# A change to a kernel

A Trainium2 kernel in raw Bass. Each change is traced through the code before it is run; then its result is given, and at the end why.

## The inputs

The reference program's inputs, by name, type and shape:

~~~text
x: float32 [50000, 256]
src: int32 [75000]
dst: int32 [75000]
L0_gnn_W1: float32 [256, 256]
L0_gnn_b1: float32 [256]
L0_gnn_W2: float32 [256, 256]
L0_gnn_b2: float32 [256]
L0_gnn_a: float32 [1]
L1_gnn_W_s: float32 [256, 8, 32]
L1_gnn_b_s: float32 [8, 32]
L1_gnn_W_r: float32 [256, 8, 32]
L1_gnn_b_r: float32 [8, 32]
L1_gnn_a_w: float32 [32]
L1_gnn_a_b: float32 [1]
L2_gnn_W: float32 [256, 128]
L2_gnn_att_src: float32 [4, 32]
L2_gnn_att_dst: float32 [4, 32]
L2_gnn_bias: float32 [128]
L2_gnn_Wp: float32 [128, 256]
L2_gnn_bp: float32 [256]
L3_gnn_W: float32 [256, 256]
L3_gnn_att_src: float32 [4, 64]
L3_gnn_att_dst: float32 [4, 64]
L3_gnn_bias: float32 [256]
~~~

## The kernel

This version passes the check below. Parts that the changes do not touch are left out, as marked.

~~~python
from contextlib import ExitStack
import numpy as np
import concourse.bass as bass
from concourse import mybir
P = 128
F32 = mybir.dt.float32
I32 = mybir.dt.int32
U8 = mybir.dt.uint8
ALU = mybir.AluOpType
ACT = mybir.ActivationFunctionType
AX = mybir.AxisListType
FAR = float(2 ** 20)
BIG = 1.0e30
EPS = 1e-5
K = 4
ROWS = K * P
LINKS = P - 1
FEAT = 256
WIDE = 268
HOPS = 4
BATCH = 10
class Layer:
    def __init__(self, heads, cols, width, row, loops):
        self.heads, self.cols, self.width, self.row, self.loops = heads, cols, width, row, loops
        self.ext = heads * (cols + 1)
        self.flat = heads * cols
class Ring:
    def __init__(self, size, first, stop):
        self.size, self.first, self.stop = size, first, stop
    def slot(self, q):
        return (q - self.first) % self.size
    def before(self, q):
        return q - self.size if q - self.size >= self.first else None
    def ends(self, first, stop):
        return range(max(first, stop - self.size), stop)
class Plan:
    HOP = 0.12
    BANKS = {"ring": 6}
    def __init__(self):
        self.parts, self.kinds = {}, set()
    def add(self, part, length, after=(), rank=0.0, landing=0.0, bank=None, emptied=()):
        assert part not in self.parts, part
        self.parts[part] = (length, [a for a in after if a], rank, landing, bank, list(emptied))
        self.kinds.add(part[:2])
# ... lines 45 to 112 left out
    def add(part, length, after=(), h=None, **more):
        e, name, d = part
        name_ = name if h is None else f"{name}{h}"
        after = list(after) + [ready, (e, name_, d - 1)]
        plan.add((e, name_, d), length, after, rank=1.0e6 + d + late[name], **more)
# ... lines 118 to 156 left out
def rings(ng):
    b, stop = 3 * ng, 7 * ng
    both = {"got": Ring(4, 0, stop), "own": Ring(3, 0, stop), "s8": Ring(2, 0, stop), "sf": Ring(4, 0, stop), "res": Ring(3, 0, stop)}
    small = both | {"tab": Ring(2, ng, 2 * ng), "rec": Ring(2, 0, ng)}
    large = both | {"tab": Ring(2, b, stop), "rec": Ring(2, b, stop), "xo": Ring(2, b, stop), "xl": Ring(1, b, stop), "z": Ring(3, b, b + ng)}
    return small, large
def schedule(nd, ng, raw):
# ... lines 164 to 167 left out
    def ring(name, q):
        return (small if q < 3 * ng else large)[name].before(q)
# ... lines 170 to 197 left out
    def emptied(q, bank):
        p, i = divmod(q, ng)
        if q < 0:
            return None
        return ("V", f"sum{bank}", q) if p < 3 else ("V", f"x1a{bank}", q) if p == 3 else ("V", f"agg{2 + bank}", q)
    def put(part, length, after=(), **more):
        add(part, length, after, rank=float(part[2]), **more)
    def gone(q, pass_parts):
        return [(e, n, q) for e, n in pass_parts[q // ng]] if q is not None else []
    for p in range(7):
# ... lines 208 to 216 left out
        for i in range(ng):
            q = p * ng + i
            s = start if i == 0 else []
            def here(*names):
                return [(n[0], n[1:], q) for n in names]
            def prior(*names):
                return [(n[0], n[1:], q - 1) for n in names] if i else []
# ... lines 224 to 327 left out
            if p >= HOPS:
# ... lines 329 to 338 left out
                    put(("V", "zl", q), 1.35, here("Szq0", "Szq1"))
                    put(("T", "lgt", q), 1.8, here("Vzl"), bank="ring", emptied=here("Slgt"))
                    put(("S", "lgt", q), 0.6, here("Tlgt") + early("T", "spr"))
                else:
                    put(("V", "sl", q), 0.7, here("Yown") + early("V", "spr") + early("T", "frs") * (j >= ng + 2))
                    put(("T", "frs", q), 1.0, here("Vsl", "Ssel"), bank="ring", emptied=here("Vfrs"))
                    put(("V", "frs", q), 0.16, here("Tfrs") + early("V", "logit") * (j >= ng + 2))
                    put(("V", "logit", q), 0.8, here("Vfrs", "Ggather") + early("T", "scan") * (j >= ng + 2) + early("V", "spr"))
                    put(("T", "scan", q), 0.6, here("Vlogit"), bank="ring", emptied=here("Vscan"))
                put(("V", "scan", q), 1.4, here("Slgt" if p == HOPS else "Tscan", "Yopn") + early("T", "max") + early("V", "scan", 1))
                put(("T", "max", q), 0.45, here("Vscan"), bank="ring", emptied=here("Vmax"))
                put(("V", "max", q), 0.65 if p == HOPS else 0.35, here("Tmax") + early("T", "spr") + early("V", "spr"))
                put(("T", "spr", q), 1.8 if p == HOPS else 1.0, here("Vmax", "Sselm"), bank="ring", emptied=here("Vspr"))
                put(("V", "spr", q), 0.75, here("Tspr", "Vmax") + early("S", "exp"))
                put(("S", "exp", q), 0.3, here("Vspr") + early("V", "merge"))
                put(("V", "vals", q), {4: 2.0, 5: 0.8, 6: 1.45}[p], here("Sexp", "Ggather"))
                me = "Gmine" if p == HOPS else "Vmine"
                put((me[0], "mine", q), 3.1 if p == HOPS else 1.3 if p == 6 else 0.75, here("Sexp", "Yown"))
                put(("V", "lead", q), 0.45, here("Vvals") + early("V", "agg3", 1))
                for k in range(K):
                    bank_ = [("V", f"agg{k - 2}", q)] if k >= 2 else [("V", f"agg{k + 2}", q - 1)] if j else [("V", "x1a0", q - 1), ("V", "x1a1", q - 1)]
                    put(("T", f"agg{k}", q), 0.6, here("Vlead" if k == 0 else f"Vagg{k - 1}", "Ssel") + bank_)
                    put(("V", f"agg{k}", q), 0.78 if p != 5 else 0.5, here(f"Tagg{k}", me))
                free_ = room if p != 5 else ([("T", "tz", q - 2)] if i >= 2 else [])
                put(("V", "merge", q), {4: 3.2, 5: 1.0, 6: 2.1}[p], here("Vagg3") + ([("S", "sqv", q - 2)] if p == 4 else []) + free_ + (here("Yxo") if p == 4 else []) + early("V", "merge", 1))
            if p == 6:
                put(("S", "sqr", q), 2.4, here("Vmerge") + [("V", "sn", q - 2)] * (i >= 2))
                put(("V", "sn", q), 0.2, here("Ssqr") + [("V", "u", q - 2)] * (i >= 2))
                put(("G", "rn", q), 1.05, here("Vsn"))
                put(("V", "u", q), 2.3, here("Grn", "Yxo") + [("S", "sqv", q - 2)] * (i >= 2))
                put(("S", "sqv", q), 2.1, here("Vu") + [("V", "sv", q - 2)] * (i >= 2))
                put(("V", "sv", q), 0.2, here("Ssqv") + [("V", "sh", q - 2)] * (i >= 2))
                put(("G", "rs", q), 1.05, here("Vsv") + [("S", "norm", q - 2)] * (i >= 2))
                put(("V", "sh", q), 0.2, here("Grs"))
                put(("S", "norm", q), 2.1, here("Vsh"))
                over = [("Y", "dst", d) for d in range(max(0, nd - 3), nd)] if i == 0 else [("G", "out", q - 1)]
                put(("G", "out", q), 5.2, here("Snorm") + over, landing=2.5)
        if p == 0:
            for b in range(ng // BATCH):
                add(("V", "ends", b), 4.0, [("G", "end", q) for q in range(BATCH * b, BATCH * (b + 1))], rank=BATCH * b + 45.0)
        if 3 <= p < 6:
            stored = [("Y", "tst", q) for q in large["tab"].ends(p * ng, p * ng + ng)] + [("Y", "xst", q) for q in large["res"].ends(p * ng, p * ng + ng)]
            if p == 3:
                stored += [("Y", "rst", q) for q in large["rec"].ends(p * ng, p * ng + ng)]
            add(("G", "patch", p + 1), 5.2, stored, landing=2.5)
            add(("Y", "patch", p + 1), 0.5, [("G", "patch", p + 1)], landing=4.0)
    return plan.run()
def build_program(nc, a, out):
# ... lines 387 to 391 left out
    ng = -(-links // (LINKS * K))
# ... lines 393 to 397 left out
    layers = {4: Layer(heads1, cols1, heads1 * (cols1 + 1), heads1 * cols1, 1),
              5: Layer(heads2, cols2, heads2 * (cols2 + 3), heads2 * (cols2 + 3), 2),
              6: Layer(heads3, cols3, heads3 * (cols3 + 3), heads3 * (cols3 + 3), 2)}
# ... lines 401 to 412 left out
    V, S, G, T, D = nc.vector, nc.scalar, nc.gpsimd, nc.tensor, nc.sync
    def dram(name, shape, dt=F32):
        return nc.dram_tensor(name, shape, dt, kind="Internal").ap()
# ... lines 416 to 430 left out
    with ctx:
        def sb(name, shape, dt=F32):
            return ctx.enter_context(nc.sbuf_tensor(name, shape, dt))
        sems = {}
        def at(name):
            if name not in sems:
                sems[name] = ctx.enter_context(nc.semaphore("s_" + name))
            return sems[name]
        psum = ctx.enter_context(nc.psum_tensor("psum", [P, 4096], F32))
        def bank(b, count=1):
            return psum[:, b * 512:(b + count) * 512]
        def slot_rows(t, i):
            return t[i * ROWS:(i + 1) * ROWS, :].rearrange("(p k) f -> p k f", k=K)
        def node_rows(t, d):
            base = min(d * ROWS, n - ROWS)
            return t[base:base + ROWS, :].rearrange("(p k) f -> p k f", k=K)
        def spread_row(v, m):
            return v.rearrange("(o m) -> o m", o=1).to_broadcast([P, m])
        ident = sb("ident", [P, P])
# ... lines 450 to 509 left out
        src_i = first.enter_context(nc.sbuf_tensor("src_i", [P, K, ng], I32))
        dst_i = first.enter_context(nc.sbuf_tensor("dst_i", [P, K, ng], I32))
        dstc = first.enter_context(nc.sbuf_tensor("dstc", [P, K, ng], F32))
        qi = first.enter_context(nc.sbuf_tensor("qi", [P, 2, nt], I32))
        with ExitStack() as tmp:
            def tb(name, shape, dt=F32):
                return tmp.enter_context(nc.sbuf_tensor(name, shape, dt))
# ... lines 517 to 637 left out
        def ring_of(name, q):
            return (small if q < stop_a else large)[name]
        def values(name, amounts):
            total, value = {}, {}
            for q in every:
                if q // ng in amounts:
                    slot = ring_of(name, q).slot(q)
                    total[slot] = total.get(slot, 0) + 16 * amounts[q // ng]
                    value[q] = total[slot]
            return value
# ... lines 648 to 658 left out
        def landed(kind, name, q, value):
            return at(f"l_{kind}{ring_of(name, q).slot(q)}"), value[q]
        def got_landed(q):
            return landed("got", "got", q, got_v)
        def own_landed(q):
            return landed("ownx" if q < ng else "own", "own", q, own_v)
        def s8_landed(q):
            return landed("s8st" if q < ng else "s8", "s8", q, s8_v)
        def xo_landed(q):
            return landed("xo", "xo", q, xo_v)
        def rec_landed(q):
            return landed("rec", "rec", q, rec_v)
        def recst_landed(q):
            return landed("recst", "rec", q, recst_v)
        def res_landed(q):
            return landed("sent", "res", q, sent_v) if q // ng == 6 else landed("res", "res", q, res_v)
        def tab_landed(q):
            return landed("tab", "tab", q, tab_v)
        def xd_landed(q):
            return landed("xd", "own", q, xd_v)
        def opn_landed(q):
            return at(f"l_opn{q % 2}"), opn_v[q]
        def all_landed(eng, transfer, ring, p):
            for q in ring.ends(p * ng, p * ng + ng):
                eng.wait_ge(*transfer(q))
        def hop_carries(p, i, k):
            return p * (nt - 1) + K * i + k
        def bank_of(name, q):
            return bank(ring_banks[fill_no[name, q] % 6])
        def filled_bank(eng, name, q):
            eng.wait_ge(at("t_fill"), fill_no[name, q] + 1)
            return bank_of(name, q)
        def free_bank(eng, name, q):
            no = fill_no[name, q]
            if no >= 6:
                eng.wait_ge(at(fills[no - 6][0]), fills[no - 6][1])
            return bank_of(name, q)
        def got_of(q):
            return got[:, ring_of("got", q).slot(q)]
        def own_of(q):
            return own[:, ring_of("own", q).slot(q)]
        def res_of(q):
            return res[:, ring_of("res", q).slot(q)]
        def sf_of(q):
            return sf[:, ring_of("sf", q).slot(q)]
        def s8_of(q):
            return s8[:, ring_of("s8", q).slot(q)]
        def tab_of(q):
            return tab[:, ring_of("tab", q).slot(q)]
        def rec_of(q):
            return rec[:, large["rec"].slot(q)]
        def z_of(q):
            slot = large["z"].slot(q)
            return z[:, slot, 0:K * FEAT] if slot < 2 else sm[:].rearrange("p t m -> p (t m)")
        def xo_of(q):
            return xo[:, large["xo"].slot(q)]
        def by_chunk(t, width):
            return t[:, 0:K * width].rearrange("p (k w) -> p k w", k=K)
        def heads_of(v, g):
            return v[:, :, 0:g.ext].rearrange("p k (h c) -> p k h c", c=g.cols + 1)
        def over(v, m):
            return v.unsqueeze(1).to_broadcast([P, m, v.shape[1]])
        ln_no = {3: 0, 4: 1, 6: 2}
        def ln_of(q):
            return ln_no[q // ng] * ng + q % ng
        def split(part):
            name, q = part
            return name, int(name[-1]) if name[-1].isdigit() else 0, q
# ... lines 727 to 762 left out
        def tensor_turn(eng, name):
            if name == "turna":
                eng.wait_ge(at("e_seg"), 1)
                T.transpose(bank(4)[0:1, 0:ng], seg[:, K - 1, P - 1:P], ident[0:ng, 0:ng]).then_inc(at("e_pe"), 1)
            else:
                eng.wait_ge(at("e_row"), 1)
                T.transpose(bank(3)[0:ng, 0:1], seg_row[:, 0:ng], ident[0:1, 0:1]).then_inc(at("e_pe"), 1)
        def tensor_rows(eng):
            eng.wait_ge(at("r_rows"), 1)
            for f in range(6):
                if f >= 2:
                    eng.wait_ge(at("r_cols"), f - 1)
                for k in range(K):
                    i = T.transpose(bank(3 + f % 2)[:, k * ng:(k + 1) * ng], row_f[f][:, k, :], ident[0:ng, 0:ng])
                i.then_inc(at("r_pe"), 1)
        def turn_rows(eng, name, q, c, src):
            o = free_bank(eng, name, q)
            for k in range(K):
                i = T.transpose(o[:, k * P:(k + 1) * P], src[:, k, c * P:(c + 1) * P], ident[:])
            i.then_inc(at("t_fill"), 1)
        def half_product(eng, name, q, h, rows_t, w, width=FEAT):
            o = free_bank(eng, name, q)
            for k in (2 * h, 2 * h + 1):
                here = o[:, (k % 2) * width:(k % 2 + 1) * width]
                for c in range(2):
                    i = T.matmul(here, rows_t[:, c, k * P:(k + 1) * P], w[:, c, :], start=(c == 0), stop=(c == 1))
            i.then_inc(at("t_fill"), 1)
        def chunk_product(eng, name, q, k, rows_t, w, width):
            o = free_bank(eng, name, q)[:, 0:width]
            for c in range(2):
                m = T.matmul(o, rows_t[:, c, k * P:(k + 1) * P], w[:, c, :], start=(c == 0), stop=(c == 1))
            m.then_inc(at("t_fill"), 1)
        def first_product(eng, name, q, f, rows_t):
            o = free_bank(eng, name, q)
            for c in range(2):
                i = T.matmul(o, w1[:, c, f * P:(f + 1) * P], rows_t[:, c, :], start=(c == 0), stop=(c == 1))
            i.then_inc(at("t_fill"), 1)
# ... lines 800 to 838 left out
        def hop_bank_free(eng, q, h):
            if q < 0:
                return
            if q < stop_a:
                eng.wait_ge(at("l_sum"), 2 * q + h + 1)
            else:
                eng.wait_ge(at("l_x1a"), 2 * (q - stop_a) + h + 1)
        def tensor_link(eng, part):
            name, h, q = split(part)
            p, i = divmod(q, ng)
            if name[:3] == "hop":
# ... lines 850 to 862 left out
                if k % 2 == 0 and (i or k):
                    eng.wait_ge(at("l_carry"), hop_carries(p, i, k))
                T.matmul(o, sf_of(q)[:, k * P:(k + 1) * P], got_of(q)[:, k * FEAT:(k + 1) * FEAT], start=(p < 3), stop=True).then_inc(at("l_agg"), 1)
            elif name[:3] == "up0":
                eng.wait_ge(at("l_mean"), 2 * q + 2)
# ... lines 868 to 898 left out
        def scanned(eng, q):
            if q // ng == HOPS:
                eng.wait_ge(at("g_sc"), q % ng + 1)
            else:
                eng.wait_ge(at("v_out"), ev_no["scan", q])
        def tensor_gat(eng, name, h, q):
# ... lines 905 to 941 left out
            elif name == "max":
                scanned(eng, q)
                o = free_bank(eng, name, q)
                for k in range(K):
                    m = T.transpose(o[:, k * g.heads:(k + 1) * g.heads], fmax[0:g.heads, par, k * P:(k + 1) * P], ident[0:g.heads, 0:g.heads])
                m.then_inc(at("t_fill"), 1)
            elif name == "spr":
                eng.wait_ge(at("v_out"), ev_no["max", q])
                eng.wait_ge(at("l_sm"), j + 1)
                o = free_bank(eng, name, q)
                w = 2 * g.heads if p == HOPS else g.heads
                for k in range(K):
                    if p == HOPS:
                        T.matmul(o[:, k * w:(k + 1) * w], sm[:, par, k * P:(k + 1) * P], by_chunk(rec_of(q), recv_w)[:, k, recv_w - w:recv_w], start=True, stop=False)
                        m = T.matmul(o[:, k * w:(k + 1) * w], lgt[0:g.heads, par, k * P:(k + 1) * P], ident[0:g.heads, 0:w], start=False, stop=True)
                    else:
                        m = T.matmul(o[:, k * w:(k + 1) * w], sm[:, par, k * P:(k + 1) * P], fm[:, par, k * w:(k + 1) * w], start=True, stop=True)
                m.then_inc(at("t_fill"), 1)
            elif name[:3] == "agg":
                k = h
                eng.wait_ge(at("g_v"), K * j + k + 1)
                if K * j + k >= 2:
                    eng.wait_ge(at("g_num"), K * j + k - 1)
                else:
                    eng.wait_ge(at("l_x1a"), 2 * ng)
                T.matmul(bank(3 + k % 2)[:, 0:g.ext], sf_[:, k * P:(k + 1) * P], got_of(q)[:, k * g.width:k * g.width + g.ext],
                         start=True, stop=True).then_inc(at("l_agg"), 1)
            elif name == "tz":
                eng.wait_ge(at("g_o"), j + 1)
                turn_rows(eng, name, q, 0, z[:, par, 0:K * P].rearrange("p (k f) -> p k f", k=K))
            elif name[:2] == "wp":
                eng.wait_ge(at("s_out"), ev_no["tz", q])
                o = free_bank(eng, name, q)
                for k in (2 * h, 2 * h + 1):
                    here = o[:, (k % 2) * FEAT:(k % 2 + 1) * FEAT]
                    m = T.matmul(here, zt[:, k * P:(k + 1) * P], wp[:], start=True, stop=True)
                m.then_inc(at("t_fill"), 1)
        def tensor_program(eng):
            for part in order["T"]:
                if part[0] == "prep":
                    tensor_prep(eng)
                elif part[0] in ("turna", "turnb"):
                    tensor_turn(eng, part[0])
                elif part[0] == "rows2":
                    tensor_rows(eng)
                elif part[0] in dense_names:
                    tensor_dense(eng, part)
                else:
                    tensor_link(eng, part)
        def turned(eng, name, q, dst):
            S.copy(dst, filled_bank(eng, name, q)[:, 0:dst.shape[1]]).then_inc(at("s_out"), 1)
        def squares_free(eng, name, d):
            if (name, d) in sq_before:
                sem, value = sq_done[sq_before[name, d]]
                eng.wait_ge(at(sem), value)
        def square_sums(eng, name, d, src, acc, scale, shift=None):
            squares_free(eng, name, d)
            for k in range(K):
                bias = shift[:, k:k + 1] if shift is not None else 0.0
                i = S.activation(squares[:, k, :], src[:, k, :], ACT.Square, bias=bias, scale=scale, accum_out=acc[:, k:k + 1])
            i.then_inc(at("d_sq"), 1)
        def scalar_dense(eng, part):
# ... lines 1004 to 1009 left out
            elif name[:2] == "rx":
                o = filled_bank(eng, f"w1{h}", d)
                if d >= 2:
                    eng.wait_ge(at("d_yw"), 2 * (d - 1))
                S.activation(h_t[:, d % 2, h, :], o, ACT.Relu, bias=nb1[:, h:h + 1], scale=-1.0).then_inc(at("d_r"), 1)
            elif name[:2] == "nr":
                eng.wait_ge(at("v_out"), ev_no[f"ux{h}", d])
                eng.wait_ge(at("t_fill"), max(fill_no["w20", d], fill_no["w21", d]) + 1)
                S.activation(h_t[:, d % 2, h, :], y1t[:, d % 2, h, :], ACT.Relu, bias=nb2[:, h:h + 1], scale=-1.0).then_inc(at("d_nr"), 1)
            elif name[:3] == "t3t":
                if d >= 1:
# ... lines 1021 to 1061 left out
        def room_in_res(eng, q):
            b = ring_of("res", q).before(q)
            if b is None:
                return
            p = b // ng
            if p == 1:
                eng.wait_ge(at("t_fill"), fill_no["up01", b] + 1)
            else:
                eng.wait_ge(*res_landed(b))
            if p in (3, 4, 5):
                eng.wait_ge(at("t_fill"), fill_no["tp1", b] + 1)
        def room_in_tab(eng, q):
            b = ring_of("tab", q).before(q)
            if b is not None:
                eng.wait_ge(*tab_landed(b))
                if b // ng == 3:
                    eng.wait_ge(at("l_za"), b % ng + 1)
        def scalar_link(eng, part):
# ... lines 1080 to 1082 left out
            if name == "sel":
                b = ring_of("sf", q).before(q)
                if b is not None:
                    eng.wait_ge(at("l_agg"), K * b + K)
                if p == 0:
                    eng.wait_ge(at("l_s8m"), i + 1)
# ... lines 1089 to 1104 left out
            elif name[:3] == "hop":
                to = q + (h == K - 1)
                eng.wait_ge(at("l_agg"), K * q + h + 1)
                eng.wait_ge(*got_landed(to))
                c = (h + 1) % K
                S.copy(got_of(to)[0:1, c * FEAT:(c + 1) * FEAT], bank(3 + h // 2)[0:1, (h % 2) * FEAT:(h % 2 + 1) * FEAT]).then_inc(at("l_carry"), 1)
            elif name[:4] == "mean":
                eng.wait_ge(at("l_sum"), 2 * q + h + 1)
# ... lines 1113 to 1120 left out
            elif name[:3] == "up1":
                o = filled_bank(eng, name, q)
                if i:
                    eng.wait_ge(at("v_out"), ev_no[name, q - 1])
                S.activation(nr_a[:, h, :], o, ACT.Relu, bias=nb1[:, h:h + 1], scale=-1.0).then_inc(at("l_r"), 1)
            elif name == "x1a":
                eng.wait_ge(at("l_x1a"), 2 * i + 2)
                b = large["z"].before(q)
                if b is not None:
                    eng.wait_ge(at("l_es"), b % ng + 1)
                S.activation(z_of(q), res_of(q).rearrange("p k f -> p (k f)"), ACT.Relu, scale=-1.0).then_inc(at("l_nr"), 1)
            elif name[:2] == "zq":
                o = filled_bank(eng, name, q)
# ... lines 1134 to 1172 left out
                m.then_inc(at("s_out"), 1)
            elif name == "tz":
                if i:
                    eng.wait_ge(at("t_fill"), max(fill_no["wp0", q - 1], fill_no["wp1", q - 1]) + 1)
                turned(eng, name, q, zt[:, :])
            elif name == "exp":
                j = q - HOPS * ng
                hk = K * layers[p].heads
                eng.wait_ge(at("g_d"), j + 1)
                if j >= 2:
                    eng.wait_ge(at("g_o"), j - 1)
                S.activation(pp[:, par, :, 0:hk], dd[:, par, :, 0:hk], ACT.Exp).then_inc(at("g_p"), 1)
            elif name == "sq":
                for c in range(2):
                    eng.wait_ge(at("v_out"), ev_no[f"wp{c}", q])
                if i >= 2:
                    eng.wait_ge(at("g_sq"), i - 1)
                    eng.wait_ge(at("g_ss"), i - 1)
                for k in range(K):
                    m = S.activation(rec[:, par, k * FEAT:(k + 1) * FEAT], res_of(q)[:, k, :], ACT.Square, scale=1.0 / 16, accum_out=l_ss[:, par, 0, k:k + 1])
                m.then_inc(at("g_sq"), 1)
            elif name == "sqr":
                eng.wait_ge(at("g_o"), q - HOPS * ng + 1)
                eng.wait_ge(at("g_sq"), ng)
                eng.wait_ge(at("g_ss"), ng)
                if i >= 2:
                    eng.wait_ge(at("g_sqn"), i - 1)
                    eng.wait_ge(at("g_sn"), i - 1)
                for k in range(K):
                    m = S.activation(rec[:, par, k * FEAT:(k + 1) * FEAT], res_of(q)[:, k, :], ACT.Square, accum_out=l_ss[:, par, 0, k:k + 1])
                m.then_inc(at("g_sqn"), 1)
            elif name == "sqv":
                if p == 6:
                    eng.wait_ge(at("g_u"), i + 1)
                else:
                    eng.wait_ge(at("l_nm"), ln_of(q) + 1)
                if ln_of(q) >= 2:
                    eng.wait_ge(at("g_sv"), ln_of(q) - 1)
                square_sums(eng, name, q, res_of(q), l_sv[:, par, 2], 1.0 / 16, l_sv[:, par, 1])
        taken_by = {3: ("r0", "r1", "tab0", "tab1"), 4: ("tab0", "tab1"), 5: ("tab0", "tab1", "tab2", "tab3")}
        def scalar_program(eng):
            eng.preload_act_table_set("natural_log_exp_and_others")
            for part in order["S"]:
                if part[0] in dense_names:
                    scalar_dense(eng, part)
                else:
                    scalar_link(eng, part)
        def vector_prep(eng):
            count = [0]
            def done(ins):
                count[0] += 1
                ins.then_inc(at("w_v"), 1)
                eng.wait_ge(at("w_v"), count[0])
            def centred(t, m):
                V.tensor_reduce(mean_w[:, 0:m], t, AX.X, ALU.add).then_inc(at("w_v"), 1)
                count[0] += 1
                eng.wait_ge(at("w_v"), count[0])
                done(V.tensor_scalar(mean_w[:, 0:m], mean_w[:, 0:m], 1.0 / FEAT, None, ALU.mult))
                done(V.tensor_tensor(t, t, mean_w[:, 0:m].unsqueeze(2).to_broadcast([P, m, FEAT]), ALU.subtract))
# ... lines 1232 to 1313 left out
            def done(ins):
                count[0] += 1
                ins.then_inc(at("e_v"), 1)
                eng.wait_ge(at("e_v"), count[0])
# ... lines 1318 to 1404 left out
            def done(ins):
                count[0] += 1
                ins.then_inc(at("r_v"), 1)
                eng.wait_ge(at("r_v"), count[0])
# ... lines 1409 to 1473 left out
        def vector_ends(eng, b):
            count = [vector_rows.count]
            def done(ins):
                count[0] += 1
                ins.then_inc(at("r_v"), 1)
                eng.wait_ge(at("r_v"), count[0])
            m = K * BATCH
            eng.wait_ge(at(f"l_end{b % 2}"), 16 * m * (b // 2 + 1))
            slot_of(eng, done, ends[:, m * b:m * (b + 1)], m, P,
                    end_i[:, :, BATCH * b:BATCH * (b + 1)].rearrange("p k g -> p g k"))
            V.memset(qf[:, 0, 0:1], 0.0).then_inc(at("l_ends"), 1)
            vector_rows.count = count[0]
# ... lines 1486 to 1611 left out
        def vector_shift(eng, q):
            par, no = q % 2, ln_of(q)
            eng.wait_ge(at("l_rs"), no + 1)
            if no >= 2:
                eng.wait_ge(at("l_ln"), no - 1)
            V.scalar_tensor_tensor(l_mo[:, par, 7, :], l_sv[:, par, 1, :], 16.0, l_mo[:, par, 6, :], ALU.mult, ALU.mult).then_inc(at("l_sh"), 1)
        def add_rows(eng, q, sem, value):
            par = q % 2
            if ln_of(q) >= 2:
                eng.wait_ge(at("d_sq"), sq_done["sqv", q - 2][1])
                eng.wait_ge(at("l_nm"), ln_of(q) - 1)
            for k in range(K):
                m = V.scalar_tensor_tensor(res_of(q)[:, k, :], res_of(q)[:, k, :], 0.0, xo_of(q)[:, k, :], ALU.add, ALU.add, accum_out=l_sv[:, par, 0, k:k + 1])
            m.then_inc(sem, 1)
            eng.wait_ge(sem, value)
            V.tensor_scalar(l_sv[:, par, 1, :], l_sv[:, par, 0, :], -1.0 / (16 * FEAT), None, ALU.mult).then_inc(at("l_nm"), 1)
        def vector_link(eng, part):
# ... lines 1629 to 1640 left out
            elif name[:3] == "sum":
                eng.wait_ge(at("l_agg"), K * q + 2 * h + 2)
                if (i, h) != (ng - 1, 1):
                    eng.wait_ge(at("l_carry"), hop_carries(p, i, 2 * h + 2))
                eng.wait_ge(*own_landed(q))
                room_in_res(eng, q)
                V.tensor_tensor(res_of(q)[:, two, :], bank(3 + h).rearrange("p (k f) -> p k f", k=2), by_chunk(own_of(q), FEAT)[:, two, :], ALU.add).then_inc(at("l_sum"), 1)
            elif name[:3] == "up1":
                eng.wait_ge(at("l_r"), 2 * i + h + 1)
# ... lines 1650 to 1657 left out
            elif name[:3] == "x1a" and name != "x1a":
                eng.wait_ge(*xo_landed(q))
                eng.wait_ge(at("l_agg"), K * q + 2 * h + 2)
                if (i, h) != (ng - 1, 1):
                    eng.wait_ge(at("l_carry"), hop_carries(p, i, 2 * h + 2))
# ... lines 1663 to 1673 left out
            elif name == "sv":
                eng.wait_ge(at("d_sq"), sq_done["sqv", q][1])
                if ln_of(q) >= 2:
                    eng.wait_ge(at("l_sh"), ln_of(q) - 1)
# ... lines 1678 to 1680 left out
            elif name in ("r0", "r1"):
# ... lines 1682 to 1684 left out
                o = filled_bank(eng, name, q)
                V.tensor_tensor(by_chunk(rec_of(q), recv_w)[:, two, 0:FEAT], o.rearrange("p (k f) -> p k f", k=2), over(br[:], 2), ALU.add).then_inc(at("v_out"), 1)
            elif name[:3] == "tab":
                room_in_tab(eng, q)
                V.tensor_tensor(by_chunk(tab_of(q), g3.width)[:, h], filled_bank(eng, name, q)[:, 0:g3.width], t3b[:], ALU.add).then_inc(at("v_out"), 1)
            elif name == "ez":
                eng.wait_ge(at("v_out"), ev_no["r1", q])
                eng.wait_ge(at("v_out"), ev_no["r0", q])
                eng.wait_ge(at("s_out"), ev_no["tab1", q])
                eng.wait_ge(at("l_w"), i + 1)
                V.tensor_tensor(by_chunk(z_of(q), FEAT), by_chunk(tab_of(q), FEAT), by_chunk(rec_of(q), recv_w)[:, :, 0:FEAT], ALU.add).then_inc(at("l_za"), 1)
                eng.wait_ge(at("l_za"), i + 1)
                zf = z_of(q)
# ... lines 1698 to 1706 left out
        def split_heads(v, g):
            return v[:, :, 0:g.flat].rearrange("p k (h c) -> p k h c", c=g.cols)
        def carry_row(got_f, q, k, row):
            g = layers[q // ng]
            weight = pp[0:1, q % 2, 0, k * g.heads:(k + 1) * g.heads]
            if q // ng == HOPS:
                V.tensor_tensor(split_heads(got_f, g)[0:1, k], row[:, 0:g.flat].rearrange("p (h c) -> p h c", h=g.heads),
                                weight.unsqueeze(2).to_broadcast([1, g.heads, g.cols]), ALU.mult)
                return V.tensor_tensor(got_f[0:1, k, g.flat:g.ext], row[:, g.flat:g.ext], weight, ALU.mult)
            return V.tensor_tensor(heads_of(got_f, g)[0:1, k], row.rearrange("p (h c) -> p h c", h=g.heads),
                                   weight.unsqueeze(2).to_broadcast([1, g.heads, g.cols + 1]), ALU.mult)
        def vector_gat(eng, name, h, q):
# ... lines 1719 to 1724 left out
            def by(t):
                return t.rearrange("p (k h) -> p k h", k=K)
# ... lines 1727 to 1785 left out
            elif name == "max" and p == HOPS:
# ... lines 1787 to 1796 left out
                V.tensor_tensor(by(dd[:, par, 1, 0:hk]), es, by(e), ALU.subtract)
                V.scalar_tensor_tensor(by_chunk(rec_of(q), recv_w)[:, :, FEAT - g.heads:FEAT], by(e), -1.0, last, ALU.mult, ALU.mult).then_inc(at("v_out"), 1)
            elif name == "spr" and p == HOPS:
                eng.wait_ge(at("v_out"), ev_no["max", q])
# ... lines 1801 to 1826 left out
            elif name == "vals" and p == HOPS:
                eng.wait_ge(at("g_p"), j + 1)
                c4, weight = split_heads(got_f, g), by(pp[:, par, 0, 0:hk])
                V.tensor_tensor(c4, c4, weight.unsqueeze(3).to_broadcast([P, K, g.heads, g.cols]), ALU.mult)
                V.tensor_copy(got_f[:, :, g.flat:g.ext], weight).then_inc(at("g_vv"), 1)
            elif name == "vals":
                eng.wait_ge(at("g_p"), j + 1)
# ... lines 1834 to 1836 left out
            elif name == "mine":
                eng.wait_ge(at("g_p"), j + 1)
                if g.loops > 1:
                    eng.wait_ge(at("g_lp"), j - ng + 1)
                eng.wait_ge(*own_landed(q))
                V.tensor_tensor(own_e, own_e, by(pp[:, par, 1, 0:hk]).unsqueeze(3).to_broadcast([P, K, g.heads, g.cols + 1]), ALU.mult).then_inc(at("g_w"), 1)
            elif name == "lead":
                eng.wait_ge(at("g_vv"), j + 1)
                if j:
                    eng.wait_ge(at("g_cr"), j)
                carry_row(got_f, q, 0, carry[:, 1 - par, 0:g.ext]).then_inc(at("g_v"), 1)
            elif name[:3] == "agg":
                k = h
                eng.wait_ge(at("l_agg"), K * q + k + 1)
                row = bank(3 + k % 2)[0:1, 0:g.ext]
                if k < K - 1:
                    carry_row(got_f, q, k + 1, row).then_inc(at("g_v"), 1)
                else:
                    if j >= 2:
                        eng.wait_ge(at("g_v"), K * (j - 1) + 1)
                    V.tensor_copy(carry[:, par, 0:g.ext], row).then_inc(at("g_cr"), 1)
                eng.wait_ge(at("g_w"), j + 1)
                V.tensor_tensor(own_f[:, k, 0:g.ext], bank(3 + k % 2)[:, 0:g.ext], own_f[:, k, 0:g.ext], ALU.add).then_inc(at("g_num"), 1)
            elif name == "merge":
                eng.wait_ge(at("g_num"), K * (j + 1))
                sums, total = (split_heads(own_f, g), own_f[:, :, g.flat:g.ext]) if p == HOPS else (own_e[:, :, :, 0:g.cols], own_e[:, :, :, g.cols])
                V.tensor_scalar(by(den[:, par, 0, 0:hk]), total, 1e-16 if p == 5 else 0.0, 1e-3, ALU.add, ALU.max).then_inc(at("g_da"), 1)
                eng.wait_ge(at("g_da"), j + 1)
                if j:
                    eng.wait_ge(at("g_o"), j)
                V.reciprocal(den[:, par, 1, 0:hk], den[:, par, 0, 0:hk]).then_inc(at("g_den"), 1)
                eng.wait_ge(at("g_den"), j + 1)
                if p == 5:
                    if i >= 2:
                        eng.wait_ge(at("t_fill"), fill_no["tz", q - 2] + 1)
                    o = z[:, par, 0:K * P].rearrange("p (k h c) -> p k h c", k=K, h=g.heads)
                else:
                    room_in_res(eng, q)
                    o = res_of(q).rearrange("p k (h c) -> p k h c", h=g.heads)
                inverse = by(den[:, par, 1, 0:hk]).unsqueeze(3).to_broadcast([P, K, g.heads, g.cols])
                if p == 6:
                    for k in range(K):
                        m = V.scalar_tensor_tensor(o[:, k], sums[:, k], 0.0, inverse[:, k], ALU.max, ALU.mult)
                    m.then_inc(at("g_o"), 1)
                else:
                    V.tensor_tensor(o, sums, inverse, ALU.mult).then_inc(at("g_o"), 1)
                eng.wait_ge(at("g_o"), j + 1)
                if p == HOPS:
                    eng.wait_ge(*xo_landed(q))
                    add_rows(eng, q, at("g_t"), i + 1)
            elif name[:2] == "wp":
                room_in_res(eng, q)
                eng.wait_ge(*xo_landed(q))
                o = filled_bank(eng, name, q)
                V.tensor_tensor(res_of(q)[:, two, :], o.rearrange("p (k f) -> p k f", k=2), xo_of(q)[:, two, :], ALU.add).then_inc(at("v_out"), 1)
            elif name == "ss":
                eng.wait_ge(at("g_sq"), i + 1)
                if i >= 2:
                    eng.wait_ge(at("g_rs"), i - 1)
                V.tensor_scalar(l_ss[:, par, 1, :], l_ss[:, par, 0, :], EPS, None, ALU.add).then_inc(at("g_ss"), 1)
            elif name == "sn":
                eng.wait_ge(at("g_sqn"), i + 1)
                if i >= 2:
                    eng.wait_ge(at("g_u"), i - 1)
                V.tensor_scalar(l_ss[:, par, 1, :], l_ss[:, par, 0, :], 1e-24, None, ALU.max).then_inc(at("g_sn"), 1)
            elif name == "u":
                eng.wait_ge(at("g_rn"), i + 1)
                eng.wait_ge(*xo_landed(q))
                if i >= 2:
                    eng.wait_ge(at("d_sq"), sq_done["sqv", q - 2][1])
                for k in range(K):
                    m = V.scalar_tensor_tensor(res_of(q)[:, k, :], res_of(q)[:, k, :], l_ss[:, par, 2, k:k + 1], xo_of(q)[:, k, :], ALU.mult, ALU.add,
# ... lines 1909 to 1926 left out
        def gpsimd_prep(eng):
            eng.memset(dst_x[:], -int(FAR)).then_inc(at("e_pad"), 1)
            eng.memset(src_x[:], 0).then_inc(at("e_pad"), 1)
            eng.iota(lane_x[:], [[0, 1]], base=0, channel_multiplier=1)
# ... lines 1931 to 1949 left out
        def gpsimd_emit(eng, i):
            size = 2 ** (bits - 1 - i)
            eng.wait_ge(at("e_buf"), i + 1)
            eng.indirect_dma_start(out=recs, out_offset=bass.IndirectOffsetOnAxis(ap=pos[:, 0, i:i + 1], axis=0),
                                   in_=links_b[i][:, 0:size, :].rearrange("p m f -> p (m f)"), in_offset=None).then_inc(at("e_sent"), 16)
            eng.indirect_dma_start(out=ctab, out_offset=bass.IndirectOffsetOnAxis(ap=pos[:, 1, i:i + 1], axis=0),
                                   in_=loops_b[i][:, 0:size], in_offset=None).then_inc(at("e_sent"), 16)
# ... lines 1957 to 1969 left out
        def gather(eng, table, dst, idx, rows_, sem):
            eng.indirect_dma_start(out=dst, out_offset=None, in_=table, in_offset=bass.IndirectOffsetOnAxis(ap=idx, axis=0),
                                   bounds_check=rows_ - 1, oob_is_err=False).then_inc(sem, 16)
        def gpsimd_patch(eng, p):
            all_landed(eng, tab_landed, large["tab"], p - 1)
            all_landed(eng, res_landed, large["res"], p - 1)
            if p == HOPS:
                all_landed(eng, recst_landed, large["rec"], p - 1)
                table, width = r1_t, recv_w
            else:
                table, width = tab_t[p], layers[p].row
            for k in range(K):
                gather(eng, table, z[0:ng, 0, k * width:(k + 1) * width], tail_i[:, k:k + 1], slots, at("l_pt"))
        def gpsimd_link(eng, part):
# ... lines 1984 to 1986 left out
            if name == "gather":
                b = ring_of("got", q).before(q)
                if b is not None:
                    eng.wait_ge(at("l_agg"), K * b + K)
                if i == 0 and p == 1:
                    all_landed(eng, res_landed, small["res"], 0)
# ... lines 1993 to 2038 left out
            elif name == "mine":
# ... lines 2040 to 2043 left out
                G.tensor_tensor(c4, c4, weight.unsqueeze(3).to_broadcast([P, K, heads1, cols1]), ALU.mult)
                G.tensor_copy(own_f[:, :, g1.flat:g1.ext], weight).then_inc(at("g_w"), 1)
            elif name == "xb":
                eng.wait_ge(at("l_ln"), ln_of(q) + 1)
                eng.wait_ge(at("t_fill"), max(fill_no["tp0", q], fill_no["tp1", q]) + 1)
                G.tensor_tensor(res_of(q), res_of(q), over((bs_c if p == 3 else bc)[:], K), ALU.add).then_inc(at("l_xb"), 1)
            elif name == "out":
# ... lines 2051 to 2054 left out
                for k in range(K):
                    eng.indirect_dma_start(out=out, out_offset=bass.IndirectOffsetOnAxis(ap=out_i[:, k, i:i + 1], axis=0),
                                           in_=res_of(q)[:, k, :], in_offset=None, bounds_check=n - 1,
                                           oob_is_err=False).then_inc(res_landed(q)[0], 16)
        def gpsimd_program(eng):
            for part in order["G"]:
# ... lines 2061 to 2072 left out
        def sync_prep(eng):
            def chunks(w):
                return w.rearrange("(c p) m -> p c m", p=P)
            def load(t, src):
                eng.dma_start(t, src, allow_slow_non_contiguous=True).then_inc(at("w_in"), 16)
            eng.wait_ge(at("e_pad"), 2)
            dst, src = a["dst"], a["src"]
            def edges(v, offset, parts, m):
                return bass.AP(tensor=v.tensor, offset=offset, ap=[[raw, parts], [1, m]])
# ... lines 2082 to 2115 left out
        def sync_rows(eng, step):
# ... lines 2117 to 2121 left out
            elif step == "rows1":
                eng.wait_ge(at("r_rows"), 1)
                eng.dma_start(dst0_t, row_f[5][:, :, 0], allow_slow_non_contiguous=True).then_inc(at("r_st"), 16)
                eng.dma_start(open_t.rearrange("g (k m) -> g k m", k=K), row_f[6][:]).then_inc(at("r_st"), 16)
                eng.wait_ge(at("r_st"), 32)
# ... lines 2127 to 2130 left out
        def sync_dense(eng, name, d):
            if name == "xin":
                eng.wait_ge(at("t_fill"), fill_no["x1", d - 2] + 1)
                eng.dma_start(x_in[:, d % 2], node_rows(a["x"], d)).then_inc(at(f"d_xin{d % 2}"), 16)
            else:
                eng.wait_ge(at("d_ln"), d + 1)
                if d == nd - 1:
                    eng.wait_ge(at(f"d_st{(d - 1) % 3}"), 16 * ((d - 1) // 3 + 1))
                eng.dma_start(node_rows(out, d), hd[:, d % 3]).then_inc(at(f"d_st{d % 3}"), 16)
        def sync_patch(eng, p):
            table, width = (r1_t, recv_w) if p == HOPS else (tab_t[p], layers[p].row)
            eng.wait_ge(at("l_pt"), 16 * K * (p - HOPS + 1))
            eng.dma_start(table.rearrange("(g j k) f -> j g (k f)", j=P, k=K)[P - 1], z[0:ng, 0, 0:K * width]).then_inc(at("l_ptst"), 16)
        def sync_link(eng, part):
            name, q = part
# ... lines 2146 to 2155 left out
            elif name == "rec":
# ... lines 2157 to 2161 left out
                else:
                    eng.wait_ge(at("g_d"), b - HOPS * ng + 1)
                    eng.wait_ge(at("t_fill"), max(fill_no[m, b] for m in ("zq0", "zq1", "spr")) + 1)
                eng.dma_start(by_chunk(rec_of(q), recv_w), slot_rows(r1_t, i)).then_inc(rec_landed(q)[0], 16)
            elif name == "s8st":
                eng.wait_ge(at("l_s8m"), i + 1)
                eng.dma_start(s8_t[i], s8_of(q)).then_inc(s8_landed(q)[0], 16)
            elif name == "xdst":
                eng.wait_ge(*own_landed(q))
                eng.dma_start(slot_rows(xd_t, i), by_chunk(own_of(q), FEAT)).then_inc(xd_landed(q)[0], 16)
            elif name == "own":
                b = ring_of("own", q).before(q)
# ... lines 2174 to 2183 left out
                elif b is not None and b // ng < HOPS:
                    eng.wait_ge(at("l_agg"), K * b + K)
                elif b is not None:
                    eng.wait_ge(at("g_o"), b - HOPS * ng + 1)
                if b is not None and b < ng:
                    eng.wait_ge(*xd_landed(b))
                table, width, row = (hop_t[p - 1], FEAT, FEAT) if p < HOPS else (tab_t[p], layers[p].width, layers[p].row)
                eng.dma_start(by_chunk(own_of(q), width)[:, :, 0:row], slot_rows(table, i)).then_inc(own_landed(q)[0], 16)
            elif name == "s8":
                if i == 0 and p == 1:
# ... lines 2194 to 2259 left out
INPUTS = ["x", "src", "dst", "L0_gnn_W1", "L0_gnn_b1", "L0_gnn_W2", "L0_gnn_b2", "L0_gnn_a", "L1_gnn_W_s", "L1_gnn_b_s",
          "L1_gnn_W_r", "L1_gnn_b_r", "L1_gnn_a_w", "L1_gnn_a_b", "L2_gnn_W", "L2_gnn_att_src", "L2_gnn_att_dst",
          "L2_gnn_bias", "L2_gnn_Wp", "L2_gnn_bp", "L3_gnn_W", "L3_gnn_att_src", "L3_gnn_att_dst", "L3_gnn_bias"]
def kernel(**inputs):
    import concourse.bacc as bacc
    from concourse.bass_utils import run_bass_kernel_spmd
    nc = bacc.Bacc("TRN2", target_bir_lowering=False, num_devices=1)
    arrays, args = {}, {}
    for name in INPUTS:
        v = np.ascontiguousarray(inputs[name])
        arrays["in_" + name] = v
        args[name] = nc.dram_tensor("in_" + name, v.shape, mybir.dt.from_np(v.dtype), kind="ExternalInput").ap()
    out = nc.dram_tensor("out", args["x"].shape, F32, kind="ExternalOutput").ap()
    build_program(nc, args, out)
    return run_bass_kernel_spmd(nc, [arrays], core_ids=[0]).results[0]["out"]
~~~

## The check

Each version is built for the chip and then run in the instruction-level simulator with its race detector on. The run must end, and the outputs must be finite and agree with the reference within bounds. A version can fail by a data race, a semaphore race, a deadlock, NaN or inf, wrong values, a read of memory that it has not written, or a refusal by the build. The simulator fills memory that was never written with NaN and refuses most reads of bytes that still belong to an earlier tile.

## Change 1, to the kernel above

~~~diff
--- before.py
+++ after.py
@@ -357,10 +357,17 @@
                 put(("V", "lead", q), 0.45, here("Vvals") + early("V", "agg3", 1))
                 for k in range(K):
                     bank_ = [("V", f"agg{k - 2}", q)] if k >= 2 else [("V", f"agg{k + 2}", q - 1)] if j else [("V", "x1a0", q - 1), ("V", "x1a1", q - 1)]
-                    put(("T", f"agg{k}", q), 0.6, here("Vlead" if k == 0 else f"Vagg{k - 1}", "Ssel") + bank_)
-                    put(("V", f"agg{k}", q), 0.78 if p != 5 else 0.5, here(f"Tagg{k}", me))
+                    if p == 6:
+                        if j > 2 * ng or k >= 2:
+                            bank_ = [("S", f"ev{k - 2}", q) if k >= 2 else ("S", f"ev{k + 2}", q - 1)]
+                        put(("T", f"agg{k}", q), 1.05, here("Vlead" if k == 0 else f"Vagg{k - 1}", "Ssel", "Vmine") + bank_)
+                        put(("V", f"agg{k}", q), 0.45, here(f"Tagg{k}"))
+                        put(("S", f"ev{k}", q), 0.42, here(f"Vagg{k}"))
+                    else:
+                        put(("T", f"agg{k}", q), 0.6, here("Vlead" if k == 0 else f"Vagg{k - 1}", "Ssel") + bank_)
+                        put(("V", f"agg{k}", q), 0.78 if p != 5 else 0.5, here(f"Tagg{k}", me))
                 free_ = room if p != 5 else ([("T", "tz", q - 2)] if i >= 2 else [])
-                put(("V", "merge", q), {4: 3.2, 5: 1.0, 6: 2.1}[p], here("Vagg3") + ([("S", "sqv", q - 2)] if p == 4 else []) + free_ + (here("Yxo") if p == 4 else []) + early("V", "merge", 1))
+                put(("V", "merge", q), {4: 3.2, 5: 1.0, 6: 1.7}[p], here("Vagg3") + (here("Sev3") if p == 6 else []) + ([("S", "sqv", q - 2)] if p == 4 else []) + free_ + (here("Yxo") if p == 4 else []) + early("V", "merge", 1))
             if p == 6:
                 put(("S", "sqr", q), 2.4, here("Vmerge") + [("V", "sn", q - 2)] * (i >= 2))
                 put(("V", "sn", q), 0.2, here("Ssqr") + [("V", "u", q - 2)] * (i >= 2))
@@ -960,12 +967,17 @@
             elif name[:3] == "agg":
                 k = h
                 eng.wait_ge(at("g_v"), K * j + k + 1)
-                if K * j + k >= 2:
+                if K * j + k >= 2 * ng * K + 2:
+                    eng.wait_ge(at("g_ev"), K * i + k - 1)
+                elif K * j + k >= 2:
                     eng.wait_ge(at("g_num"), K * j + k - 1)
                 else:
                     eng.wait_ge(at("l_x1a"), 2 * ng)
-                T.matmul(bank(3 + k % 2)[:, 0:g.ext], sf_[:, k * P:(k + 1) * P], got_of(q)[:, k * g.width:k * g.width + g.ext],
-                         start=True, stop=True).then_inc(at("l_agg"), 1)
+                o = bank(3 + k % 2)[:, 0:g.ext]
+                if p == 6:
+                    eng.wait_ge(at("g_w"), j + 1)
+                    T.matmul(o, ident[:], by_chunk(own_of(q), g.width)[:, k, 0:g.ext], start=True, stop=False)
+                T.matmul(o, sf_[:, k * P:(k + 1) * P], got_of(q)[:, k * g.width:k * g.width + g.ext], start=(p < 6), stop=True).then_inc(at("l_agg"), 1)
             elif name == "tz":
                 eng.wait_ge(at("g_o"), j + 1)
                 turn_rows(eng, name, q, 0, z[:, par, 0:K * P].rearrange("p (k f) -> p k f", k=K))
@@ -1191,6 +1203,13 @@
                 for k in range(K):
                     m = S.activation(rec[:, par, k * FEAT:(k + 1) * FEAT], res_of(q)[:, k, :], ACT.Square, scale=1.0 / 16, accum_out=l_ss[:, par, 0, k:k + 1])
                 m.then_inc(at("g_sq"), 1)
+            elif name[:2] == "ev":
+                k, w = int(name[2]), layers[6].ext
+                if k < K - 1:
+                    eng.wait_ge(at("g_v"), K * (q - HOPS * ng) + k + 2)
+                else:
+                    eng.wait_ge(at("g_cr"), q - HOPS * ng + 1)
+                S.activation(by_chunk(own_of(q), layers[6].width)[:, k, 0:w], bank(3 + k % 2)[:, 0:w], ACT.Relu).then_inc(at("g_ev"), 1)
             elif name == "sqr":
                 eng.wait_ge(at("g_o"), q - HOPS * ng + 1)
                 eng.wait_ge(at("g_sq"), ng)
@@ -1855,10 +1874,15 @@
                     if j >= 2:
                         eng.wait_ge(at("g_v"), K * (j - 1) + 1)
                     V.tensor_copy(carry[:, par, 0:g.ext], row).then_inc(at("g_cr"), 1)
+                if p == 6:
+                    return
                 eng.wait_ge(at("g_w"), j + 1)
                 V.tensor_tensor(own_f[:, k, 0:g.ext], bank(3 + k % 2)[:, 0:g.ext], own_f[:, k, 0:g.ext], ALU.add).then_inc(at("g_num"), 1)
             elif name == "merge":
-                eng.wait_ge(at("g_num"), K * (j + 1))
+                if p == 6:
+                    eng.wait_ge(at("g_ev"), K * (i + 1))
+                else:
+                    eng.wait_ge(at("g_num"), K * (j + 1))
                 sums, total = (split_heads(own_f, g), own_f[:, :, g.flat:g.ext]) if p == HOPS else (own_e[:, :, :, 0:g.cols], own_e[:, :, :, g.cols])
                 V.tensor_scalar(by(den[:, par, 0, 0:hk]), total, 1e-16 if p == 5 else 0.0, 1e-3, ALU.add, ALU.max).then_inc(at("g_da"), 1)
                 eng.wait_ge(at("g_da"), j + 1)
@@ -1874,12 +1898,7 @@
                     room_in_res(eng, q)
                     o = res_of(q).rearrange("p k (h c) -> p k h c", h=g.heads)
                 inverse = by(den[:, par, 1, 0:hk]).unsqueeze(3).to_broadcast([P, K, g.heads, g.cols])
-                if p == 6:
-                    for k in range(K):
-                        m = V.scalar_tensor_tensor(o[:, k], sums[:, k], 0.0, inverse[:, k], ALU.max, ALU.mult)
-                    m.then_inc(at("g_o"), 1)
-                else:
-                    V.tensor_tensor(o, sums, inverse, ALU.mult).then_inc(at("g_o"), 1)
+                V.tensor_tensor(o, sums, inverse, ALU.mult).then_inc(at("g_o"), 1)
                 eng.wait_ge(at("g_o"), j + 1)
                 if p == HOPS:
                     eng.wait_ge(*xo_landed(q))
~~~

### Trace

1. Hunks, in order.
   - Plan: for p == 6, T agg{k} gains Vmine and waits on S ev. V agg{k} is shortened, S ev{k} is added, and merge gains Sev3.
   - tensor_gat agg: bank release moves from g_num to g_ev in pass 6. A matmul of `ident[:]` with own, guarded by g_w, opens the group, and the sf matmul continues it. Banks 3 and 4.
   - scalar_link: new branch "ev". Relu from bank 3+k%2 into own, increments g_ev.
   - vector_gat agg: pass 6 returns after the carry. merge waits on g_ev instead of g_num.
   - vector merge: the product is one tensor_tensor for all passes; the clamp with 0.0 is gone.

2. T's bank reuse. At the first trip of pass 6, j = 2*ng.
   - k = 0: K*j+0 is below 2*ng*K+2, so it waits `g_num` >= 8*ng-1, the read of bank 3 by agg2 of the last pass 5 trip.
   - k = 1: `g_num` >= 8*ng, agg3's read of bank 4. Passes 4 and 5 give exactly 8*ng increments, so the value is reachable.
   - k = 2: `g_ev` >= 4*0+2-1 = 1, i.e. ev0, bank 3. k = 3: >= 2, ev1, bank 4.
   - i = 1, k = 0: `g_ev` >= 3, ev2, bank 3; k = 1: >= 4, ev3, bank 4.
   - Last trip, k = 3: >= 4*(ng-1)+2, its own ev1.
   Every `g_ev` value names the last S reader of that bank. V's row read precedes that reader, by step 3.

3. S against V on one bank. V's agg k, for k < 3, calls `carry_row(got_f, q, k + 1, row).then_inc(at("g_v"), 1)`. Lead brings g_v to K*j+1, so agg k brings it to K*j+k+2. The ev branch waits `K * (q - HOPS * ng) + k + 2`, the same number. For k = 3 the copy into carry raises g_cr to j+1, which ev3 awaits. V has therefore left the bank before S enters it. While S reads bank 3, V and T may be on bank 4; the PSUM page of the Trainium skill states that different banks do not collide. A collision at this handover is excluded.

4. Does S see T's finished sum? V passed `l_agg` >= K*q+k+1 before the increment S waits for, and only the second matmul carries the l_agg increment. T completes matmuls in program order, so the ident product has landed too.

5. Accumulation. The first matmul has start=True, stop=False, the second start=(p < 6) = False, stop=True. Same columns 0:ext, same 128 partitions, nothing between them on that bank. The first clears and sets the bits, the second adds. For passes 4 and 5 start is True, as before. For an ext that fits beside width (WIDE is 268) the output stays under 512 fp32 words, one bank.

6. The moving operand. own_of(q) with g.width is what sync "own" fills: columns 0:row, with row equal to width in pass 6. V's mine multiplies `own_e`, the 0:ext part, and increments g_w. T waits `g_w` >= j+1. G makes the ng increments of pass 4 and V the rest, so j+1 is met by this trip's mine. The plan now lists Vmine before Tagg, so V's order cannot place mine after an instruction that waits on that agg.

7. The in-place write to own. ev{k} writes chunk k after T has read it (step 4). T's later ident matmuls read other chunks. merge reads own_e after `g_ev` >= K*(i+1), all four. The slot is reloaded only after `g_o` for b, which follows merge. Columns ext..width are untouched by ev. Ordered throughout.

8. Relu. Old result: max(sum, 0) times the inverse. New: Relu on sum, then times the inverse, so equal. Relu also covers the denominator column; it is a sum of exp weights times counts or carries, so not negative, and V then applies max 1e-3. Relu is a filler in every table set, and the kernel already uses it on ACT. ACT reading PSUM and writing SBUF is legal.

9. The carry. `row = bank(3 + k % 2)[0:1, 0:g.ext]` once held only the sf sum. It now also holds own row 0 times its self weight. Is that contribution zero? `ident[:]` has no mask printed, so it depends on pp[0, par, 1] and own lane 0. pp's second half is made from dd, with the count of loops (g_lp) applied in a vector part that is left out, as is how row 0 is numbered. If row 0 is a slot of no node with count zero, the term vanishes. The passing p == 3 hop is also `start=(p < 3)`, with its opening matmul among the left-out lines, and S.copy carries its row 0 as well. That does not establish what masks row 0 there. This question stays open; the printed lines do not show a mask.

10. NaN through the identity: 0 times a non-finite value in one lane would spread to others. own is landed data times an exp weight. Table lanes are all written by V's tab, and no printed line makes an infinite weight. The left-out max and spr parts decide dd, so nothing more is found here.

11. Progress. S ev{k} waits on V agg{k}, V agg{k} on T, T agg{k+2} on ev{k}, merge on ev3. Each edge is also in the plan, so the engine orders agree. sqr waits g_o, after merge. V agg no longer waits g_w in pass 6, but T does. No printed pass 6 line still waits for g_num beyond 8*ng: T uses it only below K*j+k = 8*ng+2, merge only for p < 6. Other waits on it in left-out lines cannot be checked. The semaphore total for the one new name, g_ev, cannot be formed.

12. The dispatch. "ev0" matches none of the printed earlier branches (sel, hop, mean, up1, x1a, zq, tz, exp, sq), and `int(name[2])` presumes that the suffix is kept. The branch itself takes no h. The unpacking lines are left out.

13. Weighing. Bank handover, own reuse, group flags and counts all close. The riskiest new access is S reading the bank beside V's row read, closed by the g_v/g_cr waits of the ev branch. The remaining doubt is the self term of lane 0 entering the carry, which would give wrong values. The forecast is a pass, with that as the main reservation.

Verdict before the run: it passes the check (chance of passing: 62 in 100).

### Result

The version passed the check.

## Why change 1 passed

A near version failed with a data race:

~~~text
PsumBankConflict: PSUM bank conflict (core 0): DVE READ(psum) and the earlier Activation READ(psum) both use PSUM bank 3, partitions 0-31, and nothing orders them: the earlier instruction is Activation instruction #7126 and engine DVE is only synchronized with Activation instructions through #7121.
Prior Instruction I-54527 : ACT Activation wait:S[s_l_agg]>=1201 out=[dt.float32@own_set:[[3216, 128], [1, 260]]] in=[dt.float32@psum_set+1536:[[4096, 128], [1, 260]], 0, 1, 0] func=ActivationFunctionType.Relu  update:S[s_g_ev]++1
[cut]
~~~

From that version to this one:

~~~diff
--- before.py
+++ after.py
@@ -363,5 +363,5 @@
                         put(("T", f"agg{k}", q), 1.05, here("Vlead" if k == 0 else f"Vagg{k - 1}", "Ssel", "Vmine") + bank_)
                         put(("V", f"agg{k}", q), 0.45, here(f"Tagg{k}"))
-                        put(("S", f"ev{k}", q), 0.42, here(f"Tagg{k}"))
+                        put(("S", f"ev{k}", q), 0.42, here(f"Vagg{k}"))
                     else:
                         put(("T", f"agg{k}", q), 0.6, here("Vlead" if k == 0 else f"Vagg{k - 1}", "Ssel") + bank_)
@@ -1206,5 +1206,8 @@
             elif name[:2] == "ev":
                 k, w = int(name[2]), layers[6].ext
-                eng.wait_ge(at("l_agg"), K * q + k + 1)
+                if k < K - 1:
+                    eng.wait_ge(at("g_v"), K * (q - HOPS * ng) + k + 2)
+                else:
+                    eng.wait_ge(at("g_cr"), q - HOPS * ng + 1)
                 S.activation(by_chunk(own_of(q), layers[6].width)[:, k, 0:w], bank(3 + k % 2)[:, 0:w], ACT.Relu).then_inc(at("g_ev"), 1)
             elif name == "sqr":
~~~

The easiest place to break is PSUM banks 3 and 4, where pass 6 has two readers of one matmul result. V reads `row = bank(3 + k % 2)[0:1, 0:g.ext]` for the carry, and S reads all partitions for `ev{k}`. The `ev` branch waits `g_v` >= K*j+k+2 for k < 3, which V's agg k reaches with its carry multiply, or `g_cr` >= j+1 for k = 3. S therefore enters after V has left. T re-enters only on `g_ev`, and its last matmul alone raises `l_agg`.

In the near version `ev` waited `l_agg`, which releases V and S together. The message shows this: the Activation waits `S[s_l_agg]>=1201`, reads `psum_set+1536` (3*512, bank 3, so k is even; 1201 = K*q+k+1 with K = 4 makes k = 0) over 260 columns, and raises `s_g_ev`. DVE is synchronised only through #7121, not #7126. The DVE side is cut and is likely the carry row read.

The deciding rule is that two engines may not touch one bank and quadrant unordered, reads included. It comes from the message, and the PSUM page of the Trainium skill says the same of hardware. The plan line `here(f"Vagg{k}")` puts that same order into the schedule.

The trace in hindsight. The forecast was right. Step 3 decided it: lead brings `g_v` to K*j+1 and agg k to K*j+k+2, the value that `ev` awaits, and `g_cr` reaches j+1 for k = 3. The bank release values in step 2, recounted, also agree: 8*ng-1, 8*ng, then 1, 2, 3, 4 and 4*(ng-1)+2.



Steps 9, 10 and 12 rested on left-out lines. The result settles them for this check: the own row that now enters the carry does not move the output beyond the bounds, no NaN or inf spread through the identity product, and the `ev` parts are dispatched. The open doubt in step 11 about unseen waits on `g_num` is settled too, since the run ended. Why row 0 is harmless remains unprinted.

To carry over. When a second engine is given a read of a PSUM bank and quadrant that another engine already reads, check that its wait also orders it after the first reader's completion (or the first reader after its own), since waits by both on the same increment of the producer release both readers at once.
